# Filling the constant ones of the later attention groups during the last slot of the first FFN, on the Pool engine

A Trainium2 kernel in raw Bass, reviewed for correctness before it was run.

## The reference

~~~python
import numpy as np
import jax
import jax.numpy as jnp
def _softmax(x, axis=-1):
    return jax.nn.softmax(x, axis=axis)
def _gelu(x):
    return jax.nn.gelu(x, approximate=True)
def _silu(x):
    return jax.nn.silu(x)
def _sigmoid(x):
    return jax.nn.sigmoid(x)
def _layernorm(x, axis=-1, eps=1e-05):
    m = jnp.mean(x, axis=axis, keepdims=True)
    v = jnp.var(x, axis=axis, keepdims=True)
    return (x - m) / jnp.sqrt(v + eps)
def _scatter_add(tgt, idx, src, axis=0):
    return tgt.at[idx].add(src)
def _segment_sum(src, seg, n):
    return jax.ops.segment_sum(src, seg, n)
kernel_name = 'mk_macaron_d1_jaxref_r4_a49bb4'
def setup_inputs(seed: int=0):
    np.random.seed(seed)
    _w = jnp.asarray
    def _L0_attn_setup():
        import jax, jax.numpy as jnp
        import numpy as np
        B, T, D, H = (4, 512, 256, 16)
        HD = D // H
        EPS = 1e-05
        NEG = 10000000000.0
        key = jax.random.key(seed)
        k1, k2, k3 = jax.random.split(key, 3)
        return {'target': jax.random.normal(k1, (B, T, D), dtype=jnp.float32), 'w_qkv': jax.random.normal(k2, (D, 3 * D), dtype=jnp.float32) * 0.02, 'w_proj': jax.random.normal(k3, (D, D), dtype=jnp.float32) * (0.02 / np.sqrt(24.0)), 'b_proj': jnp.zeros((D,), dtype=jnp.float32), 'ln_gamma': jnp.ones((D,), dtype=jnp.float32), 'ln_beta': jnp.zeros((D,), dtype=jnp.float32)}
    _L0_attn_in = _L0_attn_setup()
    def _L0_ffn_setup():
        import jax, jax.numpy as jnp
        import numpy as np
        B, T, D_IN, D_OUT = (4, 512, 256, 256)
        N_EXPERTS, N_ACTIVE = (8, 2)
        key = jax.random.key(seed)
        k1, k2, k3, k4, k5 = jax.random.split(key, 5)
        s_in = 1.0 / np.sqrt(D_IN)
        x = jax.random.normal(k1, (B, T, D_IN), dtype=jnp.float32)
        w_router = jax.random.uniform(k2, (N_EXPERTS, D_IN), jnp.float32, -s_in, s_in)
        b_router = jax.random.uniform(k3, (N_EXPERTS,), jnp.float32, -s_in, s_in)
        w_experts = jax.random.uniform(k4, (N_EXPERTS, D_OUT, D_IN), jnp.float32, -s_in, s_in)
        b_experts = jax.random.uniform(k5, (N_EXPERTS, D_OUT), jnp.float32, -s_in, s_in)
        return {'x': x, 'w_router': w_router, 'b_router': b_router, 'w_experts': w_experts, 'b_experts': b_experts}
    _L0_ffn_in = _L0_ffn_setup()
    _d = {'L0_attn_target': _L0_attn_in['target'], 'L0_attn_w_qkv': _L0_attn_in['w_qkv'], 'L0_attn_w_proj': _L0_attn_in['w_proj'], 'L0_attn_b_proj': _L0_attn_in['b_proj'], 'L0_attn_ln_gamma': _L0_attn_in['ln_gamma'], 'L0_attn_ln_beta': _L0_attn_in['ln_beta'], 'L0_ffn_w_router': _L0_ffn_in['w_router'], 'L0_ffn_b_router': _L0_ffn_in['b_router'], 'L0_ffn_w_experts': _L0_ffn_in['w_experts'], 'L0_ffn_b_experts': _L0_ffn_in['b_experts']}
    _x0 = _d['L0_attn_target']
    _d['L0_attn_target'] = jax.random.normal(jax.random.fold_in(jax.random.key(seed), 1), (4, 1024, 256), dtype=_x0.dtype)
    del _x0
    return _d
def reference(L0_attn_target, L0_attn_w_qkv, L0_attn_w_proj, L0_attn_b_proj, L0_attn_ln_gamma, L0_attn_ln_beta, L0_ffn_w_router, L0_ffn_b_router, L0_ffn_w_experts, L0_ffn_b_experts):
    def _L0_attn_ref(target, w_qkv, w_proj, b_proj, ln_gamma, ln_beta):
        import jax, jax.numpy as jnp
        import numpy as np
        B, T, D, H = (4, 512, 256, 16)
        HD = D // H
        EPS = 1e-05
        NEG = 10000000000.0
        b, t, d = target.shape
        resid = target
        qkv = target @ w_qkv
        q, k, v = jnp.split(qkv, 3, axis=-1)
        q = q.reshape(b, t, H, HD).transpose(0, 2, 1, 3)
        k = k.reshape(b, t, H, HD).transpose(0, 2, 1, 3)
        v = v.reshape(b, t, H, HD).transpose(0, 2, 1, 3)
        scores = jnp.einsum('bhqd,bhkd->bhqk', q, k) * (1.0 / np.sqrt(HD))
        causal = (jnp.arange(t)[:, None] >= jnp.arange(t)[None, :]).astype(scores.dtype)
        scores = scores * causal - (1.0 - causal) * NEG
        attn = jax.nn.softmax(scores, axis=-1)
        out = jnp.einsum('bhqk,bhkd->bhqd', attn, v)
        out = out.transpose(0, 2, 1, 3).reshape(b, t, d)
        proj = out @ w_proj + b_proj
        x = proj + resid
        mu = jnp.mean(x, axis=-1, keepdims=True)
        var = jnp.var(x, axis=-1, keepdims=True)
        return (x - mu) * jax.lax.rsqrt(var + EPS) * ln_gamma + ln_beta
    def _L0_ffn_ref(x, w_router, b_router, w_experts, b_experts):
        import jax, jax.numpy as jnp
        import numpy as np
        B, T, D_IN, D_OUT = (4, 512, 256, 256)
        N_EXPERTS, N_ACTIVE = (8, 2)
        gamma = jax.nn.softmax(jnp.einsum('btd,ed->bte', x, w_router) + b_router, axis=-1)
        _, expert_ids = jax.lax.top_k(gamma, N_ACTIVE)
        mask = (expert_ids[..., None] == jnp.arange(N_EXPERTS)).any(axis=-2)
        y_all = jnp.einsum('btd,eod->bteo', x, w_experts) + b_experts
        y = jnp.einsum('bte,bteo->bto', mask.astype(x.dtype), y_all)
        return y
    x = L0_attn_target
    x = x + 0.5 * _L0_ffn_ref(_layernorm(x, axis=-1), L0_ffn_w_router, L0_ffn_b_router, L0_ffn_w_experts, L0_ffn_b_experts)
    x = x + _L0_attn_ref(_layernorm(x, axis=-1), L0_attn_w_qkv, L0_attn_w_proj, L0_attn_b_proj, L0_attn_ln_gamma, L0_attn_ln_beta)
    x = x + 0.5 * _L0_ffn_ref(_layernorm(x, axis=-1), L0_ffn_w_router, L0_ffn_b_router, L0_ffn_w_experts, L0_ffn_b_experts)
    return x
_drawn_inputs = setup_inputs
def setup_inputs(seed=0):
    import zlib
    import numpy as np
    out = dict(_drawn_inputs(seed))
    spreads = {'L0_attn_b_proj': (0.0, 0.1),
     'L0_attn_ln_gamma': (1.0, 0.2),
     'L0_attn_ln_beta': (0.0, 0.1)}
    factors = {'L0_attn_w_qkv': 8.0, 'L0_attn_w_proj': 8.0}
    for name, (base, spread) in spreads.items():
        noise = np.random.default_rng([zlib.crc32(name.encode()), seed]).standard_normal(out[name].shape)
        drawn = base * np.exp(spread * noise) if base else spread * noise
        out[name] = jnp.asarray(drawn.astype(out[name].dtype))
    for name, factor in factors.items():
        out[name] = (out[name] * factor).astype(out[name].dtype)
    return out
~~~

## The kernel before

This version passed the check below.

Parts that the change does not touch are left out, as marked.

~~~python
from contextlib import ExitStack
import concourse.bass as bass
import numpy as np
from concourse import mybir
F32 = mybir.dt.float32
F32R = mybir.dt.float32r
BF16 = mybir.dt.bfloat16
ALU = mybir.AluOpType
ACT = mybir.ActivationFunctionType
AX = mybir.AxisListType
ds = bass.ds
P = 128
BATCH, SEQ, D = 4, 1024, 256
TOK = BATCH * SEQ
NT = TOK // P
DK = D // P
NE = 8
HEADS, HD = 16, 16
CH = 512
TPC = CH // P
NCH = TOK // CH
EPS = 1e-5
GH = 4
HGS = HEADS // GH
NG = BATCH * HGS
KT = SEQ // P
SLOT = 32
SCALE = HD ** -0.5
MASKED = -1.0e30
ROWS = 6 * HD
MROWS = ROWS + 3
PARTS = ((0, 3), (3, 2), (5, 1))
EPIECES = NE * D // CH
WBANKS = 1 + EPIECES * DK
FIRST = (16, 23, 34, 35)
CREDIT = 8
INVERT_AT = 30
MAXIMA = (3, 3, 2, 3, 5, 4, 4, 3, 4, 3, 4, 1)
LAST_MAXIMA = (3, 3, 2, 2, 3, 3, 3, 3, 2, 1, 0, 0)
MAXIMUM_FIRST = (1, 1, 1, 1, 0, 0, 1, 1, 1, 0, 0, 1)
BEHIND = -2
PRODUCTS = ((0, 0), (1, 2), (3, 1), (6, 1), (8, 2), (8, 1), (0, 0), (7, 2), (8, 1), (0, 0), (2, 1), (0, 1))
def at(events):
    return max(events, 0) + CREDIT if isinstance(events, int) else events + CREDIT
class Group:
    def __init__(self, turn, u):
# ... lines 47 to 54 left out
def build(nc, x, w_qkv, w_proj, b_proj, ln_gamma, ln_beta, w_router, b_router, w_experts, b_experts, out):
# ... lines 56 to 58 left out
    s.q_parts = nc.dram_tensor("q_parts", (3, D, TOK), BF16).ap()
    s.k_parts = nc.dram_tensor("k_parts", (3, D, TOK), BF16).ap()
    s.att_num = nc.dram_tensor("att_num", (D, TOK), F32).ap()
    s.att_rec = nc.dram_tensor("att_rec", (HEADS, TOK), F32).ap()
# ... lines 63 to 69 left out
    with ExitStack() as ctx:
        def sb(name, shape, dt=F32, scope=ctx):
            return scope.enter_context(nc.sbuf_tensor(name, shape, dt))
# ... lines 73 to 89 left out
        s.banks = [ctx.enter_context(nc.psum_tensor(f"bank{n}", [P, CH], F32)) for n in range(8)]
# ... lines 91 to 116 left out
def ffn(nc, s, ctx, a, first):
    tag = "a" if first else "c"
    offset = s.behind_v if first else s.v_at
    def sb(name, shape, dt=F32):
        nonlocal offset
        here, size = offset, int(np.prod(shape[1:])) * (2 if dt == BF16 else 4)
        offset += -(-size // 32) * 32
        return nc.alloc_sbuf_tensor_at(f"{tag}_{name}", shape, dt, offset=here)
    every = []
    def sem(name):
        every.append(ctx.enter_context(nc.semaphore(f"{tag}_{name}")))
        return every[-1]
    q = Signals()
    if first:
        def once(name):
            return ctx.enter_context(nc.semaphore(name))
# ... lines 133 to 135 left out
        q.later_in = once("later_in")
        q.consts, q.bias_zero, q.bias_step, q.bias_placed = once("consts"), once("bias_zero"), once("bias_step"), once("bias_placed")
        q.w_turned, q.w_hi, q.w_lo, q.wqk_hi, q.wqk_lo = once("w_turned"), once("w_hi"), once("w_lo"), once("wqk_hi"), once("wqk_lo")
    q.normed_stats, q.normed_aggr, q.std_done = sem("normed_stats"), sem("normed_aggr"), sem("std_done")
# ... lines 140 to 144 left out
    q.bias_done, q.bias_ready = sem("bias_done"), sem("bias_ready")
    q.ffn_bank, q.combined, q.x_ready = sem("ffn_bank"), sem("combined"), sem("x_ready")
    q.apart = sem("apart")
    if first:
        q.st2, q.aggr2, q.std2, q.rstd2, q.norm2 = sem("st2"), sem("aggr2"), sem("std2"), sem("rstd2"), sem("norm2")
        q.xh2_ready, q.turned2, q.hi2_ready, q.lo2_ready = sem("xh2_ready"), sem("turned2"), sem("hi2_ready"), sem("lo2_ready")
        q.v_bank, q.v_ready, q.qk_bank = sem("v_bank"), sem("v_ready"), sem("qk_bank")
        q.qk_hi, q.qk_rest, q.qk_mid, q.qk_lo = sem("qk_hi"), sem("qk_rest"), sem("qk_mid"), sem("qk_lo")
        q.stored = s.qk_stored = [sem(f"stored{j}") for j in range(4)]
# ... lines 154 to 210 left out
    pairs = 2
    last_slot = NCH if first else NCH - 1
    def slots(engine, slot):
        slot(0, 0, 0)
# ... lines 215 to 219 left out
    def takes_first(c, n):
        return first and isinstance(c, int) and c == NCH - 1 and n < FIRST[0] // TPC
    def exists(c):
        return not isinstance(c, int) or 0 <= c < NCH
    def tiles(c):
        return ds(TPC * c, TPC)
# ... lines 226 to 265 left out
    def ring_wait(pe, c, i):
        if i >= 4:
            pe.wait_ge(q.combined, at(32 * c + 2 * (i - 3) if exists(c) else 32 * NCH))
            if not exists(c):
                pe.wait_ge(q.qk_rest, at(4 * (c - 2) + (i - 16) + 1))
# ... lines 271 to 274 left out
    def sync(sp):
        if first:
# ... lines 277 to 288 left out
            for t in range(TPC):
                for n in range(3):
                    at_row = 32 * t + NE * n
                    sp.dma_start(s.bias_rows[at_row:at_row + NE, t, :], be_part[:, n, :]).then_inc(q.bias_placed, 16)
            load_x(2, 2, NCH)
            sp.dma_start(s.wp[:], s.w_proj).then_inc(q.later_in, 16)
            sp.dma_start(s.bproj[:], s.b_proj).then_inc(q.later_in, 16)
            sp.dma_start(s.gamma[:], s.ln_gamma).then_inc(q.later_in, 16)
            sp.dma_start(s.beta[:], s.ln_beta).then_inc(q.later_in, 16)
        def load_attention(m, par):
# ... lines 299 to 302 left out
            for h in range(DK):
                rows = s.att_rec[h * KT:(h + 1) * KT, cols].unsqueeze(1).broadcast_to([KT, HD, CH])
                sp.dma_start(rec[par][:, h, :], rows).then_inc(loaded, 16)
        def store_parts(m):
            for j in range(4):
                dst = (s.q_parts, s.k_parts)[j // 2]
                sp.wait_ge(q.qk_lo, at(4 * m + j + 1))
                sp.dma_start(dst[:, (j % 2) * P:(j % 2 + 1) * P, ds(CH * m, CH)].rearrange("a p n -> p a n"),
                             part[j][:]).then_inc(q.stored[j], 16)
        def slot(c, par, nth):
            if first:
                if isinstance(c, int) and c == NCH:
                    sp.wait_ge(q.ffn_bank, at(16 * NCH))
                    a.load(sp, Group(0, 1))
                if isinstance(c, int) and c == NCH - 2:
                    for j in range(4):
                        sp.wait_ge(q.stored[j], at(16 * (SEQ // CH)))
# ... lines 320 to 342 left out
        else:
            sp.wait_ge(q.written, at(16 * NCH))
    def gpsimd(pool):
        if first:
            pool.memset(s.ident[:], 0.0).then_inc(q.consts, 1)
            pool.memset(s.before[:], 1.0).then_inc(q.consts, 1)
            pool.memset(s.eps[:], EPS).then_inc(q.consts, 1)
            pool.wait_ge(q.consts, 3)
            pool.affine_select(out=s.ident[:], in_=s.ident[:], compare_op=ALU.not_equal, fill=1.0, base=0,
                               pattern=[[-1, P]], channel_multiplier=1).then_inc(q.consts, 1)
            pool.memset(s.bias_rows[:], 0.0).then_inc(q.bias_zero, 1)
            before = s.before[:].rearrange("p (t e) f -> p t e f", e=NE)
            pool.affine_select(out=before, in_=before, compare_op=ALU.is_gt, fill=0.0, base=0,
                               pattern=[[0, TPC], [1, NE], [-1, NE]], channel_multiplier=0).then_inc(q.consts, 1)
        def clear_masks():
            for par in range(2):
                pool.memset(mask[par][:], 0.0).then_inc(q.mask_zero, 1)
        def add_tiles(c, which):
            for t in which:
                pool.wait_ge(q.combined, at(8 * (TPC * c + t) + 8))
                pool.sem_inc(q.apart, 1)
                pool.tensor_tensor(s.xs[:, row(c, t), :].rearrange("p a d -> p (a d)"), acc[t % 2][0][:],
                                   acc[t % 2][1][:], ALU.add).then_inc(q.x_ready, 1)
        def low_parts(m):
            for j in range(4):
                pool.wait_ge(q.qk_mid, at(4 * m + j + 1))
                pool.tensor_tensor(part[j][:, 2, :], rest[j % 2][:], part[j][:, 1, :],
                                   ALU.subtract).then_inc(q.qk_lo, 1)
        def add_bias(m):
            pool.wait_ge(q.resid_ready, at(m + 1))
            pool.wait_ge(q.xa_ready, at(2 * m))
            wide = s.bproj[:].unsqueeze(1).broadcast_to([P, TPC, D])
            pool.tensor_tensor(residb[:], resid[:], wide, ALU.add).then_inc(q.resid_bias, 1)
        def shift_x(m):
            pool.wait_ge(q.x2_ready, at(m))
            pool.sem_inc(q.apart, 1)
            pool.tensor_tensor(xb[:], s.xs[:, tiles(m), :], s.beta[:].unsqueeze(1).broadcast_to([P, TPC, D]),
                               ALU.add).then_inc(q.x_shifted, 1)
        def affine_add(m):
            pool.wait_ge(q.y_ready, at(m + 1))
            pool.tensor_tensor(yg[:], yn[:], s.gamma[:].unsqueeze(1).broadcast_to([P, TPC, D]),
                               ALU.mult).then_inc(q.scaled, 1)
            pool.wait_ge(q.scaled, at(m + 1))
            pool.wait_ge(q.x_shifted, at(m + 1))
            pool.sem_inc(q.apart, 1)
            pool.tensor_tensor(s.xs[:, tiles(m), :], yg[:], xb[:], ALU.add).then_inc(q.x2_ready, 1)
        def slot(c, par, nth):
            if first:
                if exists(c):
                    add_tiles(c, range(TPC))
                if exists(c - 1):
                    low_parts(c - 1)
                if isinstance(c, int) and c == NCH - 2:
                    a.ready_group0(pool)
            else:
                if exists(c + 2):
                    affine_add(c + 2)
                add_tiles(c, (0, 1))
                if exists(c + 3):
                    add_bias(c + 3)
                    shift_x(c + 3)
                add_tiles(c, (2, 3))
        if first:
            clear_masks()
        else:
            def lead(early, block):
                if (early, block) == (0, 1):
                    clear_masks()
                if (early, block) == (1, 4):
                    pool.wait_ge(a.expd, at(a.nexp * (NG - 2)))
                    shift_x(0)
                    add_bias(0)
                if (early, block) == (0, 0):
                    add_bias(1)
                if (early, block) == (0, 4):
                    shift_x(1)
            a.gpsimd(pool, lead)
            add_bias(2)
            shift_x(2)
        slots(pool, slot)
        if first:
            pool.wait_ge(q.qk_bank, at(4 * NCH))
    def scalar(act):
        def weights_hi(banks):
            for k in banks:
                act.wait_ge(q.w_turned, k + 1)
                if k == 0:
                    src, dst = ring[0][:, 0:DK * NE], s.wr[0][:].rearrange("p k e -> p (k e)")
                else:
                    n, half = divmod(k - 1, DK)
                    src, dst = ring[k % 4][:], s.we[0][:, half, n * CH:(n + 1) * CH]
                act.activation(dst, src, ACT.Copy).then_inc(q.w_hi, 1)
        def split_hi(m, par):
            act.wait_ge(q.turned, at(m + 1))
            act.wait_ge(q.ffn_bank, at(16 * (m - 1)))
            for h in range(DK):
                act.activation(xt[par][0][:, h, :], pt[h][:], ACT.Copy).then_inc(q.hi_ready, 1)
# ... lines 440 to 465 left out
        def split2(m):
            act.wait_ge(q.turned2, at(m + 1))
            act.wait_ge(q.v_bank, at(2 * m))
            act.wait_ge(q.qk_bank, at(4 * m))
            act.wait_ge(q.lo2_ready, at(m))
# ... lines 471 to 473 left out
        def v_out(m):
            for pair in range(2):
                act.wait_ge(q.v_bank, at(2 * m + pair + 1))
                act.sem_inc(q.apart, 1)
                act.activation(s.v_all[:, ds(TPC * m + 2 * pair, 2), :], pt[pair][:].rearrange("p (t d) -> p t d", d=D),
# ... lines 479 to 493 left out
        def norm3(m):
# ... lines 495 to 497 left out
            normalize(act, yn, lambda t: xa[:, t, :], lambda t, n: ln3[:, t, n:n + 1], q.y_ready)
        def slot(c, par, nth):
            if exists(c):
                bias_out(c, 0)
# ... lines 502 to 527 left out
        if first:
# ... lines 529 to 533 left out
            act.dma_start(wv_in, s.w_v).then_inc(q.v_in, 16)
            act.wait_ge(q.consts, 3)
            act.activation(unused[:], s.eps[:, 0:1], ACT.Exp)
            weights_hi((0,))
# ... lines 538 to 574 left out
        if first:
            for j in range(4):
                act.wait_ge(q.stored[j], at(16 * NCH))
    def tensor(pe):
        def turn(m):
            pe.wait_ge(q.xh_ready, at(m + 1))
            if first:
                pe.wait_ge(q.v_ready, at(2 * (m - 2)))
            elif isinstance(m, int):
                pe.wait_ge(q.xa_ready, at(2 * min(m + 2, NCH)))
            else:
                pe.wait_ge(q.xa_ready, at(2 * (m + 2)))
# ... lines 587 to 610 left out
        def experts(c, par, t, which=range(4)):
            for n in which:
                ring_wait(pe, c, 4 * t + n)
                pair_product(ring[n][:], s.we, slice(n * CH, (n + 1) * CH), xt[par], slice(t * P, (t + 1) * P),
                             False).then_inc(q.ffn_bank, 1)
                if (t, n) == (TPC - 1, 2) and exists(c + 1):
                    turn_mask(c + 1, 1 - par)
                if takes_first(c, n):
                    if (t, n) == (0, 0):
                        pe.wait_ge(a.consts, at(2))
                        pe.wait_ge(q.maskt_ready, at(NCH))
                    a.first_scores(pe, FIRST[0] // TPC * t + n, FIRST[0] // TPC * t + n + 1)
        def turn2(m):
            pe.wait_ge(q.xh2_ready, at(m + 1))
            pe.wait_ge(q.lo_ready, at(2 * min(m + 3, NCH) if isinstance(m, int) else 2 * (m + 3)))
            pe.wait_ge(q.v_ready, at(2 * m))
            transpose_chunk(pt, xh2).then_inc(q.turned2, 1)
        def values(m):
            pe.wait_ge(q.lo2_ready, at(m + 1))
            for pair in range(2):
                for i in range(2):
                    t = 2 * pair + i
                    last = pair_product(pt[pair][:, i * D:(i + 1) * D], s.wv, slice(0, D), xt2r, slice(t * P, (t + 1) * P),
                                        False)
                last.then_inc(q.v_bank, 1)
        def queries_keys(m, c):
            pe.wait_ge(q.lo2_ready, at(m + 1))
# ... lines 638 to 641 left out
        def project(m, par, pairs=(0, 1)):
            pe.wait_ge(q.att_ready, at(m + 1))
            pe.wait_ge(q.lo_ready, at(2 * (m - 1) if not isinstance(m, int) or m > 1 else 0))
            pe.wait_ge(q.xa_ready, at(2 * m))
            for pair in pairs:
# ... lines 647 to 651 left out
                last.then_inc(q.proj_bank, 1)
        def slot(c, par, nth):
            if not first and exists(c + 2) and not (isinstance(c, int) and c == 0):
                project(c + 2, par)
            if first and isinstance(c, int) and c == 0:
                experts(0, 0, 0, (0, 1))
                turn_mask(0, 0)
# ... lines 659 to 672 left out
            if first and not exists(c):
                pe.wait_ge(q.bias_ready, at(2 * NCH))
                pe.wait_ge(q.qk_rest, at(4 * (NCH - 1)))
                a.first_scores(pe, FIRST[0], FIRST[1])
            if first and exists(c - 1):
# ... lines 678 to 709 left out
        if first:
            pe.wait_ge(q.consts, 4)
            turn_weights(range(5))
            turn(0)
# ... lines 714 to 741 left out
        if first:
            pe.wait_ge(q.v_ready, at(2 * NCH))
            pe.wait_ge(q.qk_rest, at(4 * NCH))
    def vector(dve):
        def weights_lo(banks):
# ... lines 747 to 765 left out
        def norm(m):
            if first and isinstance(m, int) and m <= 2:
                dve.wait_ge(q.x_in[m], 16)
                dve.sem_inc(q.apart, 1)
# ... lines 770 to 813 left out
        def combine(c, par, t):
            done = 8 * (TPC * c + t)
            for n in range(4):
                dve.wait_ge(q.ffn_bank, at(16 * c + 4 * t + n + 1))
                if n == 0:
                    dve.wait_ge(q.bias_ready, at(2 * c + t // 2 + 1))
# ... lines 820 to 833 left out
        def qk_rests(m):
            for j in range(4):
                dve.wait_ge(q.qk_hi, at(4 * m + j + 1))
                dve.wait_ge(q.qk_lo, at(4 * m + j - 1))
                dve.tensor_tensor(rest[j % 2][:], ring[j][:], part[j][:, 0, :], ALU.subtract).then_inc(q.qk_rest, 1)
        def attended(m, par, nth):
            dve.wait_ge((q.num_loaded0, q.num_loaded1)[par], at(16 * 3 * (nth + 1)))
            dve.wait_ge(q.proj_bank, at(2 * (m - 1)))
            dve.tensor_tensor(att[par][:], num[par][:], rec[par][:], ALU.mult).then_inc(q.att_ready, 1)
# ... lines 843 to 855 left out
        def scale3(m):
            norm_scale(dve, m, mv3, ln3, q.rstd3, q.norm3)
        def slot(c, par, nth):
            if first and exists(c - 1):
                norm2(c - 1)
# ... lines 861 to 871 left out
            if not first and exists(c + 3):
                attended(c + 3, 1 - par, nth + 1 + par)
            if exists(c):
                combine(c, par, 2)
# ... lines 876 to 888 left out
        if first:
            norm(0)
            bias_parts()
            scale(0)
            dve.wait_ge(q.consts, 5)
            dve.sem_inc(q.apart, 1)
            dve.tensor_copy(s.ident_b[:], s.ident[:]).then_inc(q.consts, 1)
            weights_lo(range(5))
            split_lo(0, 0)
# ... lines 898 to 955 left out
def query_blocks():
    for i in range(KT):
        for lo in range(0, (i + 1) * P, CH):
            width = min(CH, (i + 1) * P - lo)
            yield i, lo, width, CH // width, lo + width == (i + 1) * P
def key_blocks():
# ... lines 962 to 977 left out
def attention(nc, s, ctx):
# ... lines 979 to 988 left out
    def sb(name, shape, dt=F32):
        nonlocal offset
        here, size = offset, int(np.prod(shape[1:])) * (2 if dt == BF16 else 4)
        offset += -(-size // 32) * 32
        return nc.alloc_sbuf_tensor_at(f"b_{name}", shape, dt, offset=here)
    a = Signals()
    a.every = every = []
    def sem(name):
        every.append(ctx.enter_context(nc.semaphore(f"b_{name}")))
        return every[-1]
    assert (NG - 1) % 3 == 0
    qs, ks, vs = [None] * 3, [None] * 3, [None] * 2
    for u in (1, 2):
        qs[u], ks[u] = sb(f"qs{u}", [MROWS, GH, SEQ], BF16), sb(f"ks{u}", [MROWS, GH, SEQ], BF16)
# ... lines 1003 to 1005 left out
    probs = [sb("probs0", [P, GH, CH])]
    vs[1] = sb("vs1", [P, KT, GH, SLOT])
    probs += [sb(f"probs{n}", [P, GH, CH]) for n in range(1, 4)]
    oev = [sb(f"oev{u}", [P, SEQ]) for u in range(2)]
    den = [sb(f"den{u}", [P, SEQ // SLOT]) for u in range(3)]
    rcp = [sb(f"rcp{u}", [P, SEQ // SLOT]) for u in range(3)]
    vs[0] = sb("vs0", [P, KT, GH, SLOT])
    qs[0], ks[0] = sb("qs0", [MROWS, GH, SEQ], BF16), sb("ks0", [MROWS, GH, SEQ], BF16)
    neg1 = [sb(f"neg1{u}", [P, GH, KT]) for u in range(3)]
# ... lines 1015 to 1019 left out
    a.os = os_ = s.banks[6:8]
    consts, vones = sem("consts"), sem("vones")
    loaded = [sem(f"loaded{u}") for u in range(3)]
    mplaced = [sem(f"mplaced{u}") for u in range(3)]
    stored = [sem(f"stored{u}") for u in range(3)]
    den_placed = [sem(f"den_placed{u}") for u in range(3)]
    mscore, mread = sem("mscore"), sem("mread")
    mfinal, mpart = sem("mfinal"), sem("mpart")
    escore, expd, kept, summed = sem("escore"), sem("expd"), sem("kept"), sem("summed")
    apart = sem("apart")
    rec_stored = [sem(f"rec_stored{u}") for u in range(3)]
    v_copied, o_copied, inverted = sem("v_copied"), sem("o_copied"), sem("inverted")
    def slots(slot):
        for g in range(NG):
            slot(Group(0, 0) + g)
    def exists(g):
        return not isinstance(g.n, int) or 0 <= g.n < NG
    def lead_step(lead, g, block):
        if isinstance(g.n, int) and g.n >= NG - 2:
            lead(NG - 1 - g.n, block)
    def stream(g):
        rest = [(g + 1, n) for n in range(early, len(munits))] if exists(g + 1) else []
        new = [(g + 2, n) for n in range(early)] if exists(g + 2) else []
        turn = [(g + 1, None)] if exists(g + 1) else []
        return rest + new[:3] + turn + new[3:]
    first_stream = ([(Group(0, 0), n) for n in range(len(munits))] + [(Group(0, 1), n) for n in range(3)] + [(Group(0, 0), None)]
                    + [(Group(0, 1), n) for n in range(3, early)])
    def place(g, n):
        return nmax + early + nmax * g.n + n, (early + n) % 3
    def exp_bank(g, unit):
        return (nexp * g.u + unit) % 3
    unit0 = [sum(len(u) for u in eunits[:b]) for b in range(nkb + 1)]
    sel_blocks = [b for b, (j, half, start, width) in enumerate(keys) if half * CH + start == j * P]
    def load(sp, g):
        sp.wait_ge(escore, at(nexp * (g.n - 2)))
        head, tok = (g.n % HGS) * (GH * HD), (g.n // HGS) * SEQ
        for part, (piece, reps) in enumerate(PARTS):
            q_src = s.q_parts[part, ds(head, GH * HD), ds(tok, SEQ)].rearrange("(c r) n -> r c n", r=HD)
            for a in range(reps):
                sp.dma_start(qs[g.u][piece + a:ROWS:6, :, :], q_src).then_inc(loaded[g.u], 16)
                k_src = s.k_parts[a, ds(head, GH * HD), ds(tok, SEQ)].rearrange("(c r) n -> r c n", r=HD)
                sp.dma_start(ks[g.u][piece + a:ROWS:6, :, :], k_src).then_inc(loaded[g.u], 16)
    def copy_values(pool, g):
        src = s.v_all[:, ds((g.n // HGS) * KT, KT), ds((g.n % HGS) * (GH * HD), GH * HD)]
        pool.tensor_copy(vs[g.n % 2][:, :, :, 0:HD], src.rearrange("p j (c r) -> p j c r", r=HD)).then_inc(v_copied, 1)
    def ones(pool, u):
        if u < 2:
            pool.memset(vs[u][:, :, :, HD:SLOT], 1.0).then_inc(vones, 1)
            pool.wait_ge(vones, at(2 * u + 1))
        pool.memset(ks[u][ROWS:MROWS, :, :], 1.0).then_inc(vones, 1)
        pool.wait_ge(vones, at(min(2 * u + 2, 5)))
    def ready_group0(pool):
        pool.memset(below[:], 0.0).then_inc(consts, 1)
        pool.wait_ge(consts, at(1))
        pool.affine_select(out=masked_b[:], in_=masked_b[:], compare_op=ALU.is_ge, fill=MASKED, base=0,
                           pattern=[[-1, P]], channel_multiplier=1).then_inc(consts, 1)
        pool.wait_ge(consts, at(2))
        ones(pool, 0)
        copy_values(pool, Group(0, 0))
    def max_scores(pe, entry, position, bank):
        g, n = entry
        pe.wait_ge(mread, at(position - 2))
        if n is None:
            pe.wait_ge(mfinal, at(g.n + 1))
            nc.tensor.transpose(ms[bank][0:GH * KT, 0:P], neg1[g.u][:].rearrange("p c i -> p (c i)"),
                                s.ident[:]).then_inc(mscore, 1)
            return
        if n == 0:
            pe.wait_ge(loaded[g.u], at(16 * 12 * (g.turn + 1)))
        i, lo, width, heads, diagonal = munits[n]
        for a, c in enumerate(heads):
            last = nc.tensor.matmul(ms[bank][:, a * width:(a + 1) * width], qs[g.u][0:ROWS, c, i * P:(i + 1) * P],
                                    ks[g.u][0:ROWS, c, lo:lo + width], start=True, stop=True)
        last.then_inc(mscore, 1)
    def max_read(dve, entry, position, bank):
        g, n = entry
        dve.wait_ge(mscore, at(position + 1))
        if n is None:
            t, r, m = turned, turned_rest, mparts[g.u]
            dve.tensor_copy(t[:], ms[bank][0:GH * KT, 0:P]).then_inc(mread, 1)
            dve.wait_ge(mread, at(position + 1))
            if not (isinstance(g.turn, int) and g.turn == 0):
                dve.wait_ge(mplaced[g.u], at(16 * 3 * g.turn))
            dve.tensor_copy(m[:, 0, :], t[:]).then_inc(mpart, 1)
            dve.wait_ge(mpart, at(5 * g.n + 1))
            dve.tensor_tensor(r[:], t[:], m[:, 0, :], ALU.subtract).then_inc(mpart, 1)
            dve.wait_ge(mpart, at(5 * g.n + 2))
            dve.tensor_copy(m[:, 1, :], r[:]).then_inc(mpart, 1)
            dve.wait_ge(mpart, at(5 * g.n + 3))
            dve.tensor_tensor(m[:, 2, :], r[:], m[:, 1, :], ALU.subtract).then_inc(mpart, 2)
            return
        i, lo, width, heads, diagonal = munits[n]
        dst = neg1[g.u][:, heads[0]:heads[0] + len(heads), i:i + 1] if lo == 0 else \
            neg2[g.u][:, heads[0]:heads[0] + len(heads), i - CH // P:i - CH // P + 1]
        if diagonal:
            for a in range(len(heads)):
                part = ms[bank][:, a * width:(a + 1) * width]
                last = dve.tensor_tensor_reduce(part, part, below[:, CH - width:CH], -1.0, 3.0e38, ALU.add, ALU.min,
                                                dst[:, a, :])
            last.then_inc(mread, 1)
# ... lines 1120 to 1122 left out
        if n == len(munits) - 1:
            dve.wait_ge(mread, at(position + 1))
            late = neg1[g.u][:, :, CH // P:KT]
            dve.tensor_tensor(late, late, neg2[g.u][:], ALU.min).then_inc(mfinal, 1)
    def first_bank(position):
        return 0 if position < FIRST[0] else position % 3
# ... lines 1129 to 1136 left out
    def sync(sp, lead):
        def place_maxima(g):
            sp.wait_ge(mpart, at(5 * g.n + 5))
            for part in range(3):
                sp.dma_start(qs[g.u][ROWS + part:ROWS + part + 1, :, :].rearrange("a c n -> a (c n)"),
                             mparts[g.u][:, part, :]).then_inc(mplaced[g.u], 16)
        def store(g):
            head, tok = (g.n % HGS) * (GH * HD), (g.n // HGS) * SEQ
            sp.wait_ge(o_copied, at(2 * g.n + 2))
            for c in range(GH):
                sp.dma_start(s.att_num[ds(head + c * HD, HD), ds(tok, SEQ)],
                             oev[g.n % 2][SLOT * c:SLOT * c + HD, :]).then_inc(stored[g.u], 16)
                sp.dma_start(den[g.u][SLOT * c:SLOT * (c + 1), :],
                             oev[g.n % 2][SLOT * c + HD:SLOT * c + HD + 1, :]).then_inc(den_placed[g.u], 16)
        def store_inverse(g):
            tok = (g.n // HGS) * SEQ
            sp.wait_ge(inverted, at(g.n + 1))
            for c in range(GH):
                dst = s.att_rec[ds((g.n % HGS) * GH + c, 1), ds(tok, SEQ)].rearrange("a (p n) -> (a p) n", p=SLOT)
                sp.dma_start(dst, rcp[g.u][SLOT * c:SLOT * (c + 1), :]).then_inc(rec_stored[g.u], 16)
        place_maxima(Group(0, 0))
        for one in s.qk_stored:
            sp.wait_ge(one, at(16 * NCH))
        def slot(g):
            if exists(g + 2):
                load(sp, g + 2)
            lead_step(lead, g, -1)
            if exists(g + (-1)):
                store(g + (-1))
            lead_step(lead, g, 0)
            if exists(g + 1):
                place_maxima(g + 1)
            if exists(g + (-1)):
                store_inverse(g + (-1))
        slots(slot)
        store(Group(0, 0) + (NG - 1))
        store_inverse(Group(0, 0) + (NG - 1))
        for u in range(3):
            sp.wait_ge(stored[u], at(16 * GH * len(range(u, NG, 3))))
            sp.wait_ge(rec_stored[u], at(16 * GH * len(range(u, NG, 3))))
    def gpsimd(pool, lead):
        for u in (1, 2):
            ones(pool, u)
        def slot(g):
            for b, (j, half, start, width) in enumerate(keys):
                if b in sel_blocks:
                    pool.wait_ge(expd, at(nexp * g.n + unit0[b + 1]))
                    pool.sem_inc(apart, 1)
                    part = probs[b % 4][:, :, 0:P]
                    pool.affine_select(out=part, in_=part, compare_op=ALU.is_ge, fill=0.0, base=0,
                                       pattern=[[0, GH], [1, P]], channel_multiplier=-1).then_inc(kept, 1)
                if b == 2 and exists(g + 1):
                    pool.wait_ge(summed, at(nkb * g.n))
                    copy_values(pool, g + 1)
                lead_step(lead, g, b)
        slots(slot)
    def scalar(act, lead):
        def copy_out(g, half):
            act.wait_ge(summed, at(nkb * g.n + (4 if half == 0 else nkb)))
            if exists(g + (-2)):
                old = g + (-2)
                act.wait_ge(stored[old.u], at(16 * GH * (old.turn + 1)))
                act.wait_ge(den_placed[old.u], at(16 * GH * (old.turn + 1)))
            act.activation(oev[g.n % 2][:, half * CH:(half + 1) * CH], os_[half][:], ACT.Copy).then_inc(o_copied, 1)
        def slot(g):
            for b, (j, half, start, width) in enumerate(keys):
                for n, heads in enumerate(eunits[b]):
                    unit = unit0[b] + n
                    act.wait_ge(escore, at(nexp * g.n + unit + 1))
                    if n == 0:
                        act.wait_ge(summed, at(nkb * g.n + b - 3))
                    hp = len(heads)
                    act.activation(probs[b % 4][:, heads[0]:heads[0] + hp, 0:width],
                                   es[exp_bank(g, unit)][:, 0:hp * width].rearrange("p (h w) -> p h w", w=width),
                                   ACT.Exp, scale=SCALE).then_inc(expd, 1)
                if b == 1 and exists(g + (-1)):
                    copy_out(g + (-1), 1)
                if b == 5:
                    copy_out(g, 0)
                lead_step(lead, g, b)
        slots(slot)
        copy_out(Group(0, 0) + (NG - 1), 1)
    def tensor(pe, lead):
        def exp_unit(g, b, n):
# ... lines 1221 to 1231 left out
        def products(g, b):
# ... lines 1233 to 1240 left out
            for c in range(GH):
                last = nc.tensor.matmul(os_[half][SLOT * c:SLOT * (c + 1), start:CH], vs[g.n % 2][:, j, c, :],
                                        probs[b % 4][:, c, 0:width], start=(j == 0),
                                        stop=(j == (half + 1) * CH // P - 1))
            last.then_inc(summed, 1)
        first_scores(pe, FIRST[-1], len(first_stream))
        pe.wait_ge(vones, at(5))
        def slot(g):
            lead_step(lead, g, -1)
            entries = list(enumerate(stream(g)))
            block = BEHIND
            for b in range(nkb):
# ... lines 1253 to 1255 left out
                for n in range(len(steps) + 1):
                    if n == min(here, len(steps)):
                        for _ in range(count):
                            if block >= 0:
                                products(g, block)
                            elif exists(g + (-1)):
                                products(g + (-1), nkb + block)
                            block += 1
                    if n < len(steps) and not steps[n]:
                        exp_unit(g, b, unit)
                        unit += 1
                    elif n < len(steps) and entries:
                        at, entry = entries.pop(0)
                        max_scores(pe, entry, *place(g, at))
                lead_step(lead, g, b)
            assert not entries and block == nkb + BEHIND
        slots(slot)
        products(Group(0, 0) + (NG - 1), nkb - 2)
        products(Group(0, 0) + (NG - 1), nkb - 1)
    def vector(dve, lead):
        first_reads(dve, FIRST[-1], len(first_stream))
        def invert(g):
            dve.wait_ge(den_placed[g.u], at(16 * GH * (g.turn + 1)))
            dve.wait_ge(rec_stored[g.u], at(16 * GH * g.turn))
            dve.reciprocal(rcp[g.u][:], den[g.u][:]).then_inc(inverted, 1)
        def slot(g):
            for at, entry in enumerate(stream(g)):
                max_read(dve, entry, *place(g, at))
                lead_step(lead, g, at)
                if at == min(INVERT_AT, len(stream(g)) - 1) and exists(g + (-1)):
                    invert(g + (-1))
            if not stream(g):
                lead_step(lead, g, 0)
            if not stream(g) and exists(g + (-1)):
                invert(g + (-1))
        slots(slot)
        lead(0, 2)
        invert(Group(0, 0) + (NG - 1))
    a.nexp, a.v_copied, a.mread, a.expd, a.o_copied, a.stored, a.rec_stored = nexp, v_copied, mread, expd, o_copied, stored, rec_stored
    a.max_banks = place(Group(0, 0) + (NG - 2), len(stream(Group(0, 0) + (NG - 2))) - 1)[0] + 1
    a.v_read, a.load, a.ready_group0, a.first_scores, a.first_reads = v_copied, load, ready_group0, first_scores, first_reads
    a.consts = consts
    a.sync, a.gpsimd, a.scalar, a.tensor, a.vector = sync, gpsimd, scalar, tensor, vector
    return a
INPUTS = ("L0_attn_target", "L0_attn_w_qkv", "L0_attn_w_proj", "L0_attn_b_proj", "L0_attn_ln_gamma", "L0_attn_ln_beta",
          "L0_ffn_w_router", "L0_ffn_b_router", "L0_ffn_w_experts", "L0_ffn_b_experts")
def kernel(**inputs):
    import numpy as np
    import concourse.bacc as bacc
    from concourse.bass_utils import run_bass_kernel_spmd
    nc = bacc.Bacc("TRN2", target_bir_lowering=False, num_devices=1)
    arrays, args = {}, []
    for name in INPUTS:
        a = np.ascontiguousarray(inputs[name])
        arrays[name] = a
        args.append(nc.dram_tensor(name, a.shape, mybir.dt.from_np(a.dtype), kind="ExternalInput").ap())
    out = nc.dram_tensor("out", (BATCH, SEQ, D), F32, kind="ExternalOutput").ap()
    build(nc, *args, out)
    r = run_bass_kernel_spmd(nc, [arrays], core_ids=[0])
    return r.results[0]["out"]
~~~

## The change

Attention needs rows of ones under the keys of all three buffer sets, and columns of ones beside the values of both value buffers. Previously Pool filled those of sets 1 and 2 on entering attention, and the tensor engine's first exponent block had to wait for them. The change splits `ones` into `ones_values` and `ones_keys` and moves these three memsets into Pool's drain slot, `c == NCH`. There each memset follows the last FFN use of the memory beneath it, so `vones` is already complete when attention starts.

~~~diff
--- before.py
+++ after.py
@@ -389,8 +389,14 @@
         def slot(c, par, nth):
             if first:
                 if exists(c):
                     add_tiles(c, range(TPC))
+                if isinstance(c, int) and c == NCH:
+                    pool.wait_ge(q.ffn_bank, at(16 * NCH))
+                    a.ones_keys(pool, 1, 3)
+                    pool.wait_ge(q.v_bank, at(2 * NCH))
+                    a.ones_keys(pool, 2, 4)
+                    a.ones_values(pool, 1, 5)
                 if exists(c - 1):
                     low_parts(c - 1)
                 if isinstance(c, int) and c == NCH - 2:
                     a.ready_group0(pool)
@@ -1061,21 +1067,22 @@
                 sp.dma_start(ks[g.u][piece + a:ROWS:6, :, :], k_src).then_inc(loaded[g.u], 16)
     def copy_values(pool, g):
         src = s.v_all[:, ds((g.n // HGS) * KT, KT), ds((g.n % HGS) * (GH * HD), GH * HD)]
         pool.tensor_copy(vs[g.n % 2][:, :, :, 0:HD], src.rearrange("p j (c r) -> p j c r", r=HD)).then_inc(v_copied, 1)
-    def ones(pool, u):
-        if u < 2:
-            pool.memset(vs[u][:, :, :, HD:SLOT], 1.0).then_inc(vones, 1)
-            pool.wait_ge(vones, at(2 * u + 1))
+    def ones_values(pool, u, nth):
+        pool.memset(vs[u][:, :, :, HD:SLOT], 1.0).then_inc(vones, 1)
+        pool.wait_ge(vones, at(nth))
+    def ones_keys(pool, u, nth):
         pool.memset(ks[u][ROWS:MROWS, :, :], 1.0).then_inc(vones, 1)
-        pool.wait_ge(vones, at(min(2 * u + 2, 5)))
+        pool.wait_ge(vones, at(nth))
     def ready_group0(pool):
         pool.memset(below[:], 0.0).then_inc(consts, 1)
         pool.wait_ge(consts, at(1))
         pool.affine_select(out=masked_b[:], in_=masked_b[:], compare_op=ALU.is_ge, fill=MASKED, base=0,
                            pattern=[[-1, P]], channel_multiplier=1).then_inc(consts, 1)
         pool.wait_ge(consts, at(2))
-        ones(pool, 0)
+        ones_values(pool, 0, 1)
+        ones_keys(pool, 0, 2)
         copy_values(pool, Group(0, 0))
     def max_scores(pe, entry, position, bank):
         g, n = entry
         pe.wait_ge(mread, at(position - 2))
@@ -1174,10 +1181,8 @@
         for u in range(3):
             sp.wait_ge(stored[u], at(16 * GH * len(range(u, NG, 3))))
             sp.wait_ge(rec_stored[u], at(16 * GH * len(range(u, NG, 3))))
     def gpsimd(pool, lead):
-        for u in (1, 2):
-            ones(pool, u)
         def slot(g):
             for b, (j, half, start, width) in enumerate(keys):
                 if b in sel_blocks:
                     pool.wait_ge(expd, at(nexp * g.n + unit0[b + 1]))
@@ -1293,9 +1298,9 @@
         invert(Group(0, 0) + (NG - 1))
     a.nexp, a.v_copied, a.mread, a.expd, a.o_copied, a.stored, a.rec_stored = nexp, v_copied, mread, expd, o_copied, stored, rec_stored
     a.max_banks = place(Group(0, 0) + (NG - 2), len(stream(Group(0, 0) + (NG - 2))) - 1)[0] + 1
     a.v_read, a.load, a.ready_group0, a.first_scores, a.first_reads = v_copied, load, ready_group0, first_scores, first_reads
-    a.consts = consts
+    a.consts, a.ones_keys, a.ones_values = consts, ones_keys, ones_values
     a.sync, a.gpsimd, a.scalar, a.tensor, a.vector = sync, gpsimd, scalar, tensor, vector
     return a
 INPUTS = ("L0_attn_target", "L0_attn_w_qkv", "L0_attn_w_proj", "L0_attn_b_proj", "L0_attn_ln_gamma", "L0_attn_ln_beta",
           "L0_ffn_w_router", "L0_ffn_b_router", "L0_ffn_w_experts", "L0_ffn_b_experts")
~~~

## The check

The check is the build for the chip, then a run in the instruction-level simulator with its race detector on. The run must end, and the outputs must be finite and agree with the reference within bounds. The ways it can end:

A. it passes
B. a data race: two accesses to the same memory (SBUF, PSUM or DRAM) that nothing orders, a PSUM bank conflict among them
C. a semaphore race: a wait that different increments can meet, or an increment or clear that is not ordered with a wait and can change what the wait sees
D. deadlock or hang: instructions wait on each other for ever, whether the build finds the cycle, the simulator stops, or the run times out
E. NaN or inf turns up in an output or on the way
F. wrong values: finite, but they differ from the reference by more than the check allows
G. a read of memory that was never written or still holds another tile's data, or an access out of bounds
H. the build refuses the kernel: no space, an operand or instruction that the hardware rules do not allow, or a check of the builder such as low-precision accumulation
I. the chip stops the program with an error

## The review, before the run

**Semaphore `vones`.** There are five increments, as before.
- `ready_group0` in slot `NCH - 2` gives 1 (`ones_values(pool, 0, 1)`) and 2 (`ones_keys(pool, 0, 2)`).
- Slot `NCH` gives 3 (`ks1`), 4 (`ks2`) and 5 (`vs1`).
- Each memset is followed by `pool.wait_ge(vones, at(nth))` with its own running count, all on one engine in this order. No wait can be met by a different increment.
- The tensor engine still does `pe.wait_ge(vones, at(5))` before its attention slots. That covers every key row and value column, so swapping `vs1` behind the keys is harmless.
- The credit of 8 on `vones` is already in force in slot `NCH - 2`, which the earlier version relied on.

**Trips.** The new block is under `isinstance(c, int) and c == NCH`. The sync engine already uses the same test to load group 1, so the slot is emitted exactly once. The memsets in `gpsimd` of attention are removed, so nothing is filled twice.

**Deadlock.** Pool now waits for `v_bank` at 2·NCH before `low_parts(NCH - 1)`.
- `values(NCH - 1)` needs `lo2_ready`, hence `turn2`, hence `x_ready` from `add_tiles(NCH - 1)`. Pool issued that in slot `NCH - 1`.
- The tensor engine's wait `q.qk_rest, at(4 * (NCH - 1))` needs only `low_parts(NCH - 2)`, also issued in slot `NCH - 1`.
- `qk_rests(NCH - 1)` stalls for `qk_lo` from j = 2 on. It would close a cycle only if `values(NCH - 1)` or score reads that it needs were placed behind it. `ring_wait` gives the query/key products positions 16 to 19 of the slot, which suggests that values come first.
- `first_scores` up to 35 stays inside group 0 (38 units) and uses only rows `0:ROWS`. It does not need the ones.

**`ks1` rows 96 to 98.** The memory is an overlay on first-FFN buffers. `a.load(sp, Group(0, 1))` already writes rows 0 to 95 at the same byte range after the same wait, `q.ffn_bank, at(16 * NCH)`. Pool has itself waited for every `combined` and for `qk_mid` through chunk `NCH - 2`, so it knows at least as much as sync does. The rows are disjoint from that load.

**`ks2` rows and `vs1` columns.** This is the place that deserves the least trust. Before, these memsets ran after `low_parts(NCH - 1)` and after `pool.wait_ge(q.qk_bank, at(4 * NCH))`. Now they run after `q.v_bank, at(2 * NCH)` only.
- Anything that only `turn2` or `values` reads (`xh2`, the value weights) is finished by then.
- Anything that `queries_keys(NCH - 1)` reads, and the `rest` and `part` tiles of that chunk, is still live.
- By the visible sizes `ks2` begins 24 KiB into the attention area and is 8 KiB. `vs1` is 4 KiB and follows `probs0` (8 KiB), so it starts at 40 KiB or later.
- `part` is excluded: in the old order its last store was still in flight during these memsets and the check passed.
- `rest`, the transposed chunk and the query/key weights are not excluded by any visible line. The distinct waits for `ks1` and for the other two suggest that the layout was consulted. An overlap would show as a race.

**Later users.** `copy_values` writes columns `0:HD`, disjoint from `HD:SLOT`. The maxima go into `qs`, not `ks`. The `qk_bank` wait still stands before Pool enters attention.

**Shapes, build, numerics.** The memset operands are unchanged, partition start 96 included. `a.ones_keys` and `a.ones_values` are exported beside `a.consts`. The values written are the same, and no arithmetic changes.

Chances: A 0.62, B 0.26, C 0.02, D 0.04, E 0.01, F 0.02, G 0.01, H 0.01, I 0.01.

Forecast: A

## The result

The version failed with a data race.

~~~text
RaceCondition: Serialization hazard (Pool instruction with Q7 core 6 writing SBUF partitions 96-111 then Pool instruction with Q7 core 0 writing SBUF partitions 96-111): the earlier instruction is Pool instruction #78 and engine Pool is only synchronized with Pool instructions through #76 when the current instruction issues; two Q7 cores both reading, or both writing, the same 16 SBUF partitions at the same time can corrupt data and hang the Pool engine (seen on trn2 hardware). Make the Pool engine wait for the earlier instruction's completion before it issues the current one.
Earlier instruction:
I-1288 :  PL TensorTensor wait:S[a_qk_mid]>=36 out=[dt.bfloat16@a_part3_119_set+1024:[[1536, 128], [1, 512]]] in=[dt.float32@a_rest1_121_set:[[512, 128], [1, 512]], dt.bfloat16@a_part3_119_set+512:[[1536, 128], [1, 512]]] op=AluOpType.subtract  update:S[a_qk_lo]++1
Current instruction:
I-1290 :  PL Memset wait:S[a_ffn_bank]>=136 out=[dt.bfloat16@b_ks1_50_set+393216:[[4096, 3], [1, 4096]]] mode=Const constant=16256  update:S[b_vones]++1
~~~

## The repair

A later version passed the same check. Against the failing version:

~~~diff
--- before.py
+++ after.py
@@ -385,18 +385,19 @@
             pool.wait_ge(q.scaled, at(m + 1))
             pool.wait_ge(q.x_shifted, at(m + 1))
             pool.sem_inc(q.apart, 1)
             pool.tensor_tensor(s.xs[:, tiles(m), :], yg[:], xb[:], ALU.add).then_inc(q.x2_ready, 1)
         def slot(c, par, nth):
             if first:
                 if exists(c):
                     add_tiles(c, range(TPC))
                 if isinstance(c, int) and c == NCH:
+                    pool.wait_ge(q.qk_lo, at(4 * (NCH - 1)))
                     pool.wait_ge(q.ffn_bank, at(16 * NCH))
                     a.ones_keys(pool, 1, 3)
                     pool.wait_ge(q.v_bank, at(2 * NCH))
                     a.ones_keys(pool, 2, 4)
                     a.ones_values(pool, 1, 5)
                 if exists(c - 1):
                     low_parts(c - 1)
                 if isinstance(c, int) and c == NCH - 2:
                     a.ready_group0(pool)
~~~

## Why

The two instructions can be placed from the message. `NCH` is 4096 / 512 = 8 and `at` adds `CREDIT`, which is 8.

The earlier one waits `S[a_qk_mid]>=36`. In `low_parts` that wait is `at(4 * m + j + 1)`, so 4m + j = 27, which gives m = 6 and j = 3. The operands agree: `part3`, `rest1`, and offset 1024 for `part[j][:, 2, :]`. It is the last subtraction of `low_parts(NCH - 2)`, which Pool issues at the end of slot 7.

The current one waits `S[a_ffn_bank]>=136`, which is 16 · 8 + 8. It is the memset of `a.ones_keys(pool, 1, 3)` in slot `NCH`, over `ks[u][ROWS:MROWS, :, :]`, partitions 96 to 98. In slot 8 `exists(c)` is false, so no `add_tiles` comes between the two.

The subtraction covers 128 partitions, and core 6 writes 96-111 of it. The message gives core 0 as the writer of those partitions for the memset, which starts at partition 96. That cores are counted from an instruction's start partition is an inference from this, and it does not fit the fixed split on the page named next, under which core 6 would write 96-111 in both instructions. The Trainium skill's GPSIMD Engine Reference says that consecutive Pool instructions are no barrier between cores. Core 0 may therefore start the memset once its own share of the subtraction is done, while core 6 is still writing. The hazard goes by groups of 16 partitions: the message names no common bytes, and the two tensors need not share any.

Nothing made Pool wait for that subtraction.
- Before j = 3, `vector` waits `q.qk_lo, at(4 * m + j - 1)`, that is 26 increments, through j = 1 of this chunk. Pool then waits on `qk_mid`, so through that chain it learns that j = 1 is complete.
- If the four subtractions are #75 to #78, j = 1 is #76, the number in the message. The lines that raise `qk_mid` are left out, so this is an inference.
- The `ffn_bank` wait concerns the tensor engine's products. The message shows that it adds nothing beyond #76.

The earlier version filled `vs[1]` first. That memset covers 128 partitions, as the subtraction does. Then came `pool.wait_ge(vones, at(2 * u + 1))`, and only then the key rows. By that wait Pool knew that an instruction later than `low_parts` was complete. `ones(pool, 0)` had the same order, and `ready_group0` still has it. The change put `ones_keys(pool, 1, 3)` first, straight behind `low_parts(NCH - 2)`, so the completion wait disappeared with the reordering. Whether left-out lines also ordered the old version is not shown.

The repair is one line, `pool.wait_ge(q.qk_lo, at(4 * (NCH - 1)))`. It waits for 28 increments. `low_parts` raises `qk_lo` once per subtraction, so 28 is reached only when the four of chunk 6 and all before them are complete. `low_parts(7)` is issued later in the slot, so no later increment can meet the wait. The awaited subtractions stand earlier in Pool's code, so the wait cannot block for ever.

This is a cure: it is the completion wait that the message asks for, on the producing instruction. The `ffn_bank` and `v_bank` waits, and the order of keys before values, are unchanged in the version that passed. They were not at fault once this wait stood in front. The `ks2` and `vs1` memsets need no further wait, because each follows the `vones` wait of the one before.

## On a chip

It could do harm: the message itself says that two Q7 cores writing the same 16 SBUF partitions at once can corrupt data and hang the Pool engine, seen on trn2 hardware, and the Trainium skill's GPSIMD page confirms that cores may run in different instructions. The `ffn_bank` wait gives no delay here: `add_tiles(7)`, which stands before `low_parts(6)`, waits for 256 increments of `combined`, and `combine` waits for all 128 products on the way to them (two increments per product, by the counts in `ring_wait`). Whether the two would really overlap depends on how far apart the cores run, which nothing shown measures.

## The review in hindsight

The step that went wrong is "so swapping `vs1` behind the keys is harmless." It judged the order of the memsets only by their reader, the tensor engine. It did not ask what the wait between the `vs1` memset and the `ks1` memset did for Pool itself. The removed lines of `ones` show a 128-partition memset and a `vones` wait before the key rows. The new slot puts a memset that starts at partition 96 directly behind the 128-partition writes of `low_parts`.

The review also wrote that Pool "knows at least as much as sync does" and that "The rows are disjoint from that load." Both treat the danger as shared bytes. A `qk_mid` wait starts a subtraction; it does not show that the subtraction has finished. No printed Pool line waited on `qk_lo`. The review noted "partition start 96 included", but only for operand legality.

Its 0.26 for B rested on another cause, an overlap of `rest`, the transposed chunk or the weights with `ks2` and `vs1`. The repaired version keeps those memsets in place and passes, so that suspicion was empty. The counts of `vones` were right, and the repaired version, which keeps the moved waits, does not deadlock.

## What to carry to other kernels

When Pool instructions are moved or reordered, compare the start partitions of those with no completion wait between them: a write that begins at a partition other than 0, soon after a write over all 128, can put two Q7 cores on the same 16 partitions even where no byte is shared. Pool's program order does not separate them; check that Pool waits for the earlier instruction's completion in between, at a count that cannot be reached without it. Before moving a memset that is followed by a wait, ask which later instruction on the same engine that wait was protecting.
